# A change to a kernel

A Trainium2 kernel in raw Bass. Each change is traced through the code before it is run; then its result is given, and at the end why.

## The inputs

From the reference program:

~~~python
kernel_name = 'mk_gnn_resnorm_d2_gnn_r32_3bb84b'
~~~

The reference program's inputs, by name, type and shape:

~~~text
x: float32 [256, 768]
src: int32 [4096]
dst: int32 [4096]
L0_gnn_W1: float32 [768, 6144]
L0_gnn_a_src1: float32 [8, 768]
L0_gnn_a_dst1: float32 [8, 768]
L0_gnn_b1: float32 [6144]
L0_gnn_W2: float32 [6144, 768]
L0_gnn_a_src2: float32 [1, 768]
L0_gnn_a_dst2: float32 [1, 768]
L0_gnn_b2: float32 [768]
L1_gnn_W1: float32 [768, 1024]
L1_gnn_a_src1: float32 [4, 256]
L1_gnn_a_dst1: float32 [4, 256]
L1_gnn_b1: float32 [1024]
L1_gnn_g1: float32 [1024]
L1_gnn_be1: float32 [1024]
L1_gnn_Wr1: float32 [768, 1024]
L1_gnn_br1: float32 [1024]
L1_gnn_W2: float32 [1024, 768]
L1_gnn_a_src2: float32 [1, 768]
L1_gnn_a_dst2: float32 [1, 768]
L1_gnn_b2: float32 [768]
L1_gnn_g2: float32 [768]
L1_gnn_be2: float32 [768]
L1_gnn_Wr2: float32 [1024, 768]
L1_gnn_br2: float32 [768]
~~~

## The kernel

This version passes the check below. Parts that the changes do not touch are left out, as marked.

~~~python
from contextlib import ExitStack
import concourse.bass as bass
from concourse import mybir
ALU = mybir.AluOpType
ACT = mybir.ActivationFunctionType
F32 = mybir.dt.float32
F32R = mybir.dt.float32r
BF16 = mybir.dt.bfloat16
I32 = mybir.dt.int32
P = 128
N = 256
NT = N // P
D = 768
KD = D // P
H0 = 8
H1, C1 = 4, 256
HC = H1 * C1
KH = HC // P
E = 4096
ET = E // P
BANK = 512
SLOPE = 0.2
EPS = 1e-5
FAR = -1.0e30
CH = KD
RG = 3
POOL_CH = CH
DVE_CH = CH - POOL_CH
FIRST = 1
PHASES = 2 * H0
A_CONV2, A_GAT1A, A_GAT1B, A_GAT2 = H0, H0 + 1, H0 + 2, H0 + 3
HH = H1 // 2
HW = HH * C1
def block1_plan():
# ... lines 35 to 38 left out
    used0 = CH * PHASES
    def group(what, part, k, width, who, slots, used):
# ... lines 41 to 45 left out
        for m, (slot, need) in enumerate(zip(slots, used)):
# ... lines 47 to 50 left out
            plan.append(dict(what=what, part=part, k=k + m, width=width, raw_group=g, raw_at=m * width,
                             first=m == 0, chunks=len(slots), free=free, full=16 * loads[g],
# ... lines 53 to 56 left out
    slots_w = CH * D // HW
    wide = 4 * KD
    for i in range(0, wide, 3):
        slots, needs = [], []
        for j in range(i, i + 3):
            slots.append(j % slots_w)
            if j < slots_w:
                needs.append(used0 - CH + (HW * (j + 1) - 1) // D + 1)
            else:
                needs.append(used0 + j - slots_w + 1)
        half, k = divmod(i, KD)
        group("W1" if half < 2 else "Wr1", half % 2, k, HW, "dve" if i in (6, 9) else "pool", slots, needs)
    for i in range(0, 2 * KH, 2):
        slots, needs = [], []
        for j in (i, i + 1):
            slot = (j + 4) % CH
            slots.append(slot)
            if j < CH:
# ... lines 75 to 77 left out
            else:
                needs.append(used0 + wide + j - CH + 1)
        group("W2" if i < KH else "Wr2", 0, i % KH, D, "dve" if i in (6, 12) else "pool", slots, needs)
    return plan
def build_gnn(nc, x, src, dst, b0_W1, b0_as1, b0_ad1, b0_b1, b0_W2, b0_as2, b0_ad2, b0_b2,
# ... lines 83 to 85 left out
    wide_chunks = 2 * KD
    ctx = ExitStack()
    with ctx:
        def sb(name, shape, dt=F32):
            return ctx.enter_context(nc.sbuf_tensor(name, shape, dt))
        def sem(name):
            return ctx.enter_context(nc.semaphore(name))
        x_sb = sb("x_sb", [P, NT, D])
        xT_hi = sb("xT_hi", [P, KD, N], F32R)
        xT_lo = sb("xT_lo", [P, KD, N], F32R)
        counts = sb("counts", [P, NT, N])
        far = sb("far", [P, NT, N])
        ident = sb("ident", [P, P])
        zeros = sb("zeros", [P, BANK], BF16)
# ... lines 100 to 105 stand in the diff
        att = sb("att", [P, 2 * HC])
        hs = sb("hs", [P, NT * HC])
        h_hi = sb("h_hi", [P, NT * HC], F32R)
        h_lo = sb("h_lo", [P, NT * HC], F32R)
        pT_hi = sb("pT_hi", [P, H1, NT, N], F32R)
# ... lines 111 to 116 left out
        e2 = sb("e2", [P, H1, NT, N])
        b1_plus = sb("b1_plus", [P, H0 * KD])
        b1_minus = sb("b1_minus", [P, H0 * KD])
        b1_rows = sb("b1_rows", [H0 * KD, P])
# ... lines 121 to 142 left out
        half = sb("half", [P, 1])
        hot_homes = [t.bitcast(BF16) for t in (am[:].rearrange("p a b c -> p (a b c)"),
                                               z[:], rows_hc[:, 0:2, :].rearrange("p a c -> p (a c)"),
                                               rows_hc[:, 2:4, :].rearrange("p a c -> p (a c)"))]
        per_home = ET // len(hot_homes)
# ... lines 148 to 154 stand in the diff
        NAT_AT = [0, 6 * BANK]
        X1T_AT = [3 * BANK, 5 * BANK]
        X1T_PARTS = [4, KD]
        H1_PART = KH // 2
# ... lines 159 to 164 stand in the diff
        chunk_used = sem("chunk_used")
        first_loaded = sem("first_loaded")
        x_loaded = sem("x_loaded")
        b2_loaded = sem("b2_loaded")
        edges_loaded = sem("edges_loaded")
# ... lines 170 to 173 left out
        zeros_set = sem("zeros_set")
        consts = sem("consts")
        iota_ready = sem("iota_ready")
        xT_ps = sem("xT_ps")
# ... lines 178 to 186 stand in the diff
        b1_ready = sem("b1_ready")
        xb_done = sem("xb_done")
        hs_done = sem("hs_done")
        h_lo0_done = sem("h_lo0_done")
# ... lines 191 to 251 left out
        FIRST_PHASE = 0
# ... lines 253 to 258 left out
        def split_hi(eng, p, c, reused=True):
            if p is FIRST_PHASE and c == 0:
                eng.wait_ge(first_loaded, 16)
            elif c % 2 == 0 or p is FIRST_PHASE and c == 1:
                eng.wait_ge(raw_full[c // 2], 16 * p + 16)
            if reused:
                eng.wait_ge(chunk_used, CH * p + c - CH + 1)
            eng.activation(slot_hi(c), raw_chunk(c), ACT.Copy).then_inc(hi_done, 1)
        def lo_count(p, c):
            if c < POOL_CH and not (p is FIRST_PHASE and c < FIRST):
# ... lines 269 to 272 left out
        def split_lo(eng, p, c):
            eng.wait_ge(hi_done, CH * p + c + 1)
            eng.tensor_tensor(slot_lo(c), raw_chunk(c), slot_hi(c).bitcast(F32), ALU.subtract)\
               .then_inc(lo_count(p, c)[0], 1)
        def split_hi1(eng, q):
            if q["first"]:
# ... lines 279 to 326 left out
        def projected(h):
            return CH if isinstance(h, int) and h == 0 else 2 * CH * h
        def late(a):
            return a - H0
        def before_late(a):
            return before(a) - 2 * H0
# ... lines 333 to 342 left out
        def h1T_at(half_at, i):
            return (4 + 2 * i + half_at) * BANK
# ... lines 345 to 352 left out
        WT_AT = [T_AT, 2 * BANK]
# ... lines 354 to 364 left out
        def _(sp):
            w1 = b0_W1.rearrange("(k p) (h c) -> p k h c", p=P, c=D)
            w2 = b0_W2.rearrange("(h k p) c -> p h k c", p=P, k=KD)
# ... lines 368 to 386 left out
            sp.wait_ge(counted, NT)
# ... lines 388 to 391 left out
            with sp.Fori(2, H0) as h:
                load_phase(2 * h - 1, w1_of(h))
                load_phase(2 * h, w2_of(h - 1))
            load_phase(PHASES - 1, w2_of(H0 - 1))
            views = {"W1": b1_W1, "Wr1": b1_Wr1, "W2": b1_W2, "Wr2": b1_Wr2}
            for q in plan:
                if not q["first"]:
# ... lines 399 to 414 left out
        def _(pool):
            pool.memset(half[:, :], -0.5).then_inc(half_set, 1)
            pool.memset(zeros[:, :], 0.0).then_inc(zeros_set, 1)
            pool.memset(ident[:, :], 0.0).then_inc(consts, 1)
            pool.wait_ge(consts, 1)
# ... lines 420 to 425 stand in the diff
                for i in tiles:
                    pool.wait_ge(h_hi_done, 2 * a + i + 1)
                    pool.tensor_tensor(feat(h_lo, a, i), summed(a, i), feat(h_hi, a, i).bitcast(F32),
                                       ALU.subtract).then_inc(h_lo_done, 1)
# ... lines 430 to 438 left out
            for i in range(NT):
                pool.tensor_tensor(x_sb[:, i, :], x_sb[:, i, :], rows_d[:, 3, :], ALU.add).then_inc(xb_done, 1)
            with pool.Fori(1, H0) as h:
                head(h)
            def inverse_root(n, i):
                pool.wait_ge(ve_done, NT * n + i + 1)
                pool.tensor_tensor(rstd[:, i:i + 1], ve[:, i:i + 1], half[:, :], ALU.pow).then_inc(rstd_done, 1)
                if n == 2:
                    pool.wait_ge(rstd_done, NT * n + i + 1)
                    pool.tensor_tensor(rstd[:, i:i + 1], rstd[:, i:i + 1], rz[:, i:i + 1], ALU.mult)\
                        .then_inc(rstd_scaled, 1)
                    pool.wait_ge(rstd_scaled, i + 1)
                if (n, i) in ON_ACT:
                    pool.wait_ge(rstd_done, NT * n + i + 1)
                    pool.wait_ge(minus_mean_done, ON_ACT.index((n, i)) + 1)
                    pool.tensor_tensor(offset[:, i:i + 1], minus_mean[:, i:i + 1], rstd[:, i:i + 1], ALU.mult)\
# ... lines 455 to 478 left out
            pool.tensor_tensor(rows_d[:, 2, :], rows_d[:, 2, :], rows_d[:, 3, :], ALU.add).then_inc(be_added, 1)
# ... lines 480 to 483 left out
            for i in range(NT):
                pool.tensor_tensor(shift(i), x_sb[:, i, :], rows_d[:, 2, :], ALU.add).then_inc(shifted, 1)
# ... lines 486 to 497 left out
            pool.tensor_tensor(y1, y1, rows_d[:, 1, :], ALU.mult).then_inc(scaled, 1)
# ... lines 499 to 501 left out
        def _(act):
            def load_att(n, a_src, a_dst, width, reused=True):
                if reused:
                    act.wait_ge(a_dst_done, 2 * n)
                for half_at, v in ((0, a_src), (1, a_dst)):
                    act.dma_start(att[:, half_at * width:(half_at + 1) * width], v.partition_broadcast(P))\
                       .then_inc(att_loaded, 16)
            def att_row(t, h):
                return t[bass.ds(h, 1), :]
            act.wait_ge(half_set, 1)
            act.activation(rstd[:, 0:1], half[:, :], ACT.Exp)
# ... lines 513 to 528 stand in the diff
                        act.wait_ge(tile0_done, tile0)
                    elif i == 0 or tile0 is not None:
                        act.wait_ge(chunk_used, chunks)
                    act.activation(feat(hs, a, i), source_at(a, i), ACT.Copy).then_inc(hs_done, 1)
            def projected_hi(h):
                act.wait_ge(a_dst_done, 2 * h + 2)
                for i in range(NT):
                    act.activation(feat(h_hi, h, i), source_at(h, i), ACT.Copy).then_inc(h_hi_done, 1)
            def features_hi(a, tiles=range(NT)):
                for i in tiles:
# ... lines 539 to 542 left out
                    act.activation(feat(h_hi, a, i), summed(a, i), ACT.Copy).then_inc(h_hi_done, 1)
            def layer_norm(n, i, to, t):
                act.wait_ge(offset_done, ON_ACT.index((n, i)) + 1)
                act.activation(to, t, ACT.Identity, bias=offset[:, i:i + 1], scale=rstd[:, i:i + 1])\
                   .then_inc(act_normed, 1)
            y = [z[:, i * D:(i + 1) * D] for i in range(NT)]
            def exps(a):
                act.wait_ge(bias_done, 2 * a + 2)
                for k in range(first_head(a), first_head(a) + heads_of(a)):
                    for i in range(NT):
                        c = 2 * k + i
                        act.activation(e1[:, k, i, :], am[:, k, i, :], ACT.Exp, bias=bias1[:, c:c + 1])\
                           .then_inc(exps_done, 1)
                        act.activation(e2[:, k, i, :], am[:, k, i, :], ACT.Exp, bias=bias2[:, c:c + 1],
                                       scale=SLOPE).then_inc(exps_done, 1)
            def exps0(h):
                act.wait_ge(bias_done, 2 * h + 2)
                for i in (1, 0):
                    act.activation(e1[:, 0, i, :], am_at(i), ACT.Exp, bias=bias1[:, i:i + 1]).then_inc(e_done, 1)
                    act.activation(am_at(i), am_at(i), ACT.Exp, bias=bias2[:, i:i + 1], scale=SLOPE)\
                       .then_inc(e_done, 1)
            def weights_hi(a):
                for k in range(heads_of(a)):
                    act.wait_ge(pT_ps, pT_before(a) + k + 1)
                    at = pT_at(a, k)
                    act.activation(pT_hi[:, first_head(a) + k, :, :].rearrange("p j n -> p (j n)"),
                                   ps[:, at:at + 2 * N], ACT.Copy).then_inc(pT_hi_done, 1)
            def weights_tiles_hi(a):
                for i in range(NT):
                    act.wait_ge(wt_ps, tiles_before(a) + i + 1)
                    act.activation(*weights_tile(pT_hi, i), ACT.Copy).then_inc(wt_hi_done, 1)
            def elu(h):
                for q in range(3):
                    act.wait_ge(agg_done, 3 * h + q + 1)
                    for c in range(2):
                        t = 2 * q + c
                        at = elu_at(h, q) + c * N
                        act.activation(z[:, t * N:(t + 1) * N], ps[:, at:at + N], ACT.Relu,
                                       bias=b1_minus[:, bass.ds(KD * h + t, 1)], scale=-1.0).then_inc(elu_relu, 1)
# ... lines 582 to 587 left out
            def elu_hi(h, q):
                act.wait_ge(z_done, 6 * h + 2 * q + 2)
                at = elu_at(h, q)
                act.activation(zT_hi[:, 2 * q:2 * q + 2, :].rearrange("p k n -> p (k n)"),
                               ps[:, at:at + 2 * N], ACT.Copy, bias=-1.0).then_inc(z_hi_done, 1)
            def att_for(h, last=False):
                if last:
                    load_att(h, b0_as2[0:1, :], b0_ad2[0:1, :], D)
                else:
                    load_att(h, att_row(b0_as1, h), att_row(b0_ad1, h), D)
            def softmax_and_elu(h, last=False):
# ... lines 599 to 601 left out
                for c in range(4):
                    split_hi(act, 2 * h + 1, c)
                weights_hi(h)
                for c in (4, 5):
                    split_hi(act, 2 * h + 1, c)
                elu(h)
            def head(h, last=False):
# ... lines 609 to 618 stand in the diff
            split_hi(act, 2, 3)
            weights_hi(0)
            act.wait_ge(b1_ready, 2)
            elu(0)
            split_hi(act, 2, 4)
            split_hi(act, 2, 5)
            softmax_and_elu(1)
            with act.Fori(2, H0 - 1) as h:
                head(h)
            head(H0 - 1, last=True)
            act.wait_ge(xb_done, NT)
            act.dma_start(rows_d[:, 3, :], b1_br2.partition_broadcast(P)).then_inc(rows_loaded, 16)
            def chunks_hi(first, end):
                for q in plan[first:end]:
                    split_hi1(act, q)
            for i in range(NT):
                features_copy(A_CONV2, CH * PHASES, tile0=1, tiles=(i,))
# ... lines 636 to 638 left out
            load_att(A_GAT1A, b1_as1.rearrange("h c -> (h c)"), b1_ad1.rearrange("h c -> (h c)"), HC)
# ... lines 640 to 643 left out
            for i in range(NT):
                for part in range(2):
                    act.wait_ge(x1T_ps, 2 * i + part + 1)
                    act.activation(*x1T_part(xT_hi, i, part), ACT.Copy).then_inc(x1T_hi_done, 1)
            features_copy(A_GAT1A, None, tile0=2, tiles=(0,))
            chunks_hi(9, 14)
            features_copy(A_GAT1A, plan[KD - 1]["n"] + 1, tile0=2, tiles=(1,))
# ... lines 651 to 654 left out
            features_copy(A_GAT1B, plan[2 * KD - 1]["n"] + 1)
# ... lines 656 to 668 left out
            def h1_hi(half_at, i):
                act.wait_ge(h1T_ps, NT * half_at + i + 1)
                act.activation(*h1T_part(zT_hi, half_at, i), ACT.Copy).then_inc(h1T_hi_done, 1)
# ... lines 672 to 681 left out
            features_copy(A_GAT2, plan[4 * KD + KH - 1]["n"] + 1, tile0=3, tiles=(1,))
# ... lines 683 to 690 left out
        def _(pe):
            def pieces(i):
                return ((0, BANK, 0), (BANK, D, BANK)) if i == 0 else ((0, N, D), (N, D, 2 * BANK))
            def product(at, i, lhs_hi, lhs_lo, w_hi, w_lo, start, stop, bank2_wait=None, piece=None):
                last = None
                for n, (a, b) in enumerate(three(lhs_hi, lhs_lo, w_hi, w_lo)):
                    for lo, hi, to in pieces(i) if piece is None else pieces(i)[piece:piece + 1]:
                        if to == 2 * BANK and n == 0 and bank2_wait is not None:
                            pe.wait_ge(*bank2_wait)
                        last = pe.matmul(ps[:, at + to:at + to + hi - lo], a, b[:, lo:hi],
                                         start=start and n == 0 and to != D,
                                         stop=stop and n == PASSES - 1, skip_group_check=True)
# ... lines 703 to 707 left out
            def keep_warm(times, at):
                for _ in range(times):
                    pe.matmul(ps[:, at:at + BANK], zeros[:, 0:P], zeros[:, :], start=True, stop=True)
            def project_chunk(p, h, c, loop=False, at=PROJ):
                chunk(p, c)
                for i in range(NT):
                    by_piece = c == 0 and i == 1 and loop
                    for piece in (0, 1) if by_piece else (None,):
                        wait = (z_lo_done, 3 * h - 2) if by_piece else None
                        last = product(at, i, node_tile(xT_hi, c, i), node_tile(xT_lo, c, i),
                                       slot_hi(c), slot_lo(c), c == 0, c == CH - 1, wait, piece=piece)
# ... lines 719 to 727 left out
            def scores(a):
                pe.wait_ge(a_src_done, before(a) + 2 * heads_of(a))
                for k in range(heads_of(a)):
                    for j in range(NT):
                        c, at = 2 * (first_head(a) + k) + j, s_at(a, k) + j * P
                        last = pe.transpose(ps[:, at:at + P], a_s[:, c:c + 1].to_broadcast([P, P]), ident[:, :])
                last.then_inc(scores_bc, 1)
            def weights(a):
                for k in range(heads_of(a)):
# ... lines 737 to 740 left out
                    t = e2 if scaled_late(a) else am
                    for j in range(NT):
                        for i in range(NT):
                            at = pT_at(a, k) + j * N + i * P
                            last = pe.transpose(ps[:, at:at + P], t[:, first_head(a) + k, i, j * P:(j + 1) * P],
                                                ident[:, :])
                    last.then_inc(pT_ps, 1)
            def weights_tiles(a):
                for i in range(NT):
                    pe.wait_ge(p_done, before(a) + i + 1)
                    for j in range(NT):
                        last = pe.transpose(ps[:, WT_AT[i] + j * P:WT_AT[i] + (j + 1) * P],
                                            e2[:, 0, i, j * P:(j + 1) * P], ident[:, :])
                    last.then_inc(wt_ps, 1)
            def aggregate_T(h):
                pe.wait_ge(h_lo0_done, 2 * h + 2)
                pe.wait_ge(pT_lo_done, h + 1)
                for q in range(3):
                    for c in range(2):
                        ch = (2 * q + c) * P
                        at = elu_at(h, q) + c * N
                        for j in range(NT):
                            f = [feat(t, 0, j)[:, ch:ch + P] for t in (h_hi, h_lo)]
                            for n, (a, b) in enumerate(three(*f, pT_hi[:, 0, j, :], pT_lo[:, 0, j, :])):
                                last = pe.matmul(ps[:, at:at + N], a, b,
                                                 start=c == 0 and j == 0 and n == 0,
                                                 stop=j == NT - 1 and n == PASSES - 1, skip_group_check=True)
                    last.then_inc(agg_done, 1)
            def aggregate(a):
                pe.wait_ge(h_lo_done, 2 * late(a) + 2)
                for i in range(NT):
                    pe.wait_ge(wt_lo_done, tiles_before(a) + i + 1)
                    for j in range(NT):
                        w = [t[:, 0, j, i * P:(i + 1) * P] for t in (pT_hi, pT_lo)]
                        for n, (l, r) in enumerate(three(*w, feat(h_hi, a, j), feat(h_lo, a, j))):
                            for lo, hi in ((0, BANK), (BANK, D)):
# ... lines 777 to 779 left out
            pe.wait_ge(zeros_set, 1)
            keep_warm(8, PROJ)
            pe.wait_ge(consts, 2)
            pe.wait_ge(x_loaded, 16)
# ... lines 784 to 814 stand in the diff
            def clear_acc(b):
                pe.matmul(ps[:, ACC + b * BANK:ACC + (b + 1) * BANK], zeros[:, 0:P], zeros[:, :],
                          start=True, stop=False, skip_group_check=True)
            pe.wait_ge(h_lo0_done, NT)
# ... lines 819 to 823 left out
            def rest_of_head(h):
                for c in range(CH):
# ... lines 826 to 833 left out
            with pe.Fori(2, H0) as h:
                for c in range(CH):
                    project_chunk(2 * h - 1, h, c, loop=True)
                rest_of_head(h)
            def last_accumulate(c, i, piece=None):
                return product(ACC, i, node_tile(zT_hi, c, i), node_tile(zT_lo, c, i), slot_hi(c), slot_lo(c),
                               False, c == CH - 1, piece=piece)
            for c in range(CH):
                if c % 2 == 0:
                    pe.wait_ge(z_lo_done, 3 * (H0 - 1) + c // 2 + 1)
# ... lines 844 to 846 left out
            for c in range(CH):
                last_accumulate(c, 1, piece=1)
            pe.wait_ge(hs_done, 2 * late(A_CONV2) + 1)
            for c in range(CH):
                last_accumulate(c, 1, piece=0).then_inc(chunk_used, 1)
            pe.wait_ge(z_lo_done, 3 * H0)
# ... lines 853 to 861 left out
            def transpose_x1(i):
# ... lines 863 to 866 left out
                for k in range(KD):
                    at = X1T_AT[i] + k * P
                    last = pe.transpose(ps[:, at:at + P], x_sb[:, i, k * P:(k + 1) * P], ident[:, :])
# ... lines 870 to 873 left out
            def wide_product(q, at, tiles=range(NT)):
                pe.wait_ge(lo_by[q["who"]], q["lo"])
                k, w = q["k"], q["ring_at"]
                for i in tiles:
                    to = at + i * HC + q["part"] * HW
                    for n, (a, b) in enumerate(three(node_tile(xT_hi, k, i), node_tile(xT_lo, k, i),
                                                     ring_hi[:, w:w + HW], ring_lo[:, w:w + HW])):
                        last = pe.matmul(ps[:, to:to + HW], a, b, start=k == 0 and n == 0,
                                         stop=k == KD - 1 and n == PASSES - 1)
                if NT - 1 in tiles:
                    last.then_inc(chunk_used, 1)
                elif k == KD - 1:
# ... lines 886 to 891 left out
            w1a, w1b, wr1a, wr1b = (plan[n * KD:(n + 1) * KD] for n in range(4))
# ... lines 893 to 903 left out
            def aggregate_half(a):
                pe.wait_ge(h_lo_done, 2 * late(a) + 2)
                pe.wait_ge(pT_lo_done, pT_before(a) + HH)
                for i in range(NT):
                    for k in range(HH):
                        for j in range(NT):
                            f = [feat(t, a, j)[:, k * C1:(k + 1) * C1] for t in (h_hi, h_lo)]
                            w = [t[:, first_head(a) + k, j, i * P:(i + 1) * P] for t in (pT_hi, pT_lo)]
                            for n, (l, r) in enumerate(three(*w, *f)):
                                to = i * HC + (a - A_GAT1A) * HW + k * C1
                                last = pe.matmul(ps[:, to:to + C1], l, r, start=k == 0 and j == 0 and n == 0,
                                                 stop=j == NT - 1 and n == PASSES - 1, skip_group_check=True)
                    last.then_inc(nat_done, 1)
            for q in wr1a:
# ... lines 918 to 921 left out
                wide_product(q, 4 * BANK)
            def transpose_h1(half_at, i):
                pe.wait_ge(h1_done, NT * half_at + i + 1)
                for k in range(H1_PART):
                    at = h1T_at(half_at, i) + k * P
                    ch = i * HC + (half_at * H1_PART + k) * P
                    last = pe.transpose(ps[:, at:at + P], z[:, ch:ch + P], ident[:, :])
                last.then_inc(h1T_ps, 1)
            for q in wr1b:
# ... lines 931 to 937 left out
                wide_product(q, 4 * BANK)
            w2 = plan[4 * KD:4 * KD + KH]
            wr2 = plan[4 * KD + KH:]
# ... lines 941 to 962 left out
            for q in wr2[:H1_PART]:
                if q["k"] == 1:
                    scores(A_GAT2)
                for i in range(NT):
                    if q["k"] == H1_PART - 1 and i == 1:
                        weights_tiles(A_GAT2)
                    last = narrow_product(q, 3 * BANK, i)
                last.then_inc(chunk_used, 1)
            aggregate(A_GAT2)
            for q in wr2[H1_PART:]:
                last = narrow_product(q, 3 * BANK, 0)
            last.then_inc(tile0_done, 1)
            for q in wr2[H1_PART:]:
                last = narrow_product(q, 3 * BANK, 1, piece=1)
            last.then_inc(own_bank_done, 1)
            pe.wait_ge(r2_added, 1)
            for q in wr2[H1_PART:]:
                narrow_product(q, 3 * BANK, 1, piece=0).then_inc(chunk_used, 1)
        @block.vector
        def _(dve):
# ... lines 983 to 1007 stand in the diff
                junk = (e1, e2)[half_at][:].rearrange("p a b c -> p (a b c)")
                for i in tiles:
                    if half_at == 0 and in_block0(a):
                        dve.wait_ge(chunk_used, projected(a))
                    elif half_at == 0:
                        dve.wait_ge(hs_done, 2 * late(a) + i + 1)
                    of = source_at(a, i) if in_block0(a) else feat(hs, a, i)
                    for k in range(first_head(a), first_head(a) + n):
                        at = (k * NT + i) * w if n > 1 else i * D
                        dve.tensor_tensor_reduce(junk[:, at:at + w],
# ... lines 1018 to 1020 left out
                                                 ALU.mult, ALU.add, t[:, 2 * k + i:2 * k + i + 1])\
                           .then_inc(done, 1)
            def add_b2(i):
                dve.tensor_tensor(summed(A_GAT2, i), feat(hs, A_GAT2, i), rows_d[:, 0, :], ALU.add)\
# ... lines 1025 to 1040 left out
            def maxima(a):
                upto = before(a) + 2 * heads_of(a)
                first = first_head(a)
                small = slice(2 * first, 2 * (first + heads_of(a)))
                dve.wait_ge(a_dst_done, upto)
                dve.wait_ge(scores_bc, a + 1)
                dve.tensor_scalar(a_d2[:, small], a_d[:, small], SLOPE, None, ALU.mult)
                for k in range(heads_of(a)):
                    for i in range(NT):
                        c = 2 * (first + k) + i
                        dve.tensor_tensor_reduce(am[:, first + k, i, :], ps[:, s_at(a, k):s_at(a, k) + N],
                                                 far[:, i, :], 1.0, -3.0e38, ALU.add, ALU.max, mx[:, c:c + 1])\
                           .then_inc(masked, 1)
                dve.wait_ge(masked, upto)
                dve.tensor_tensor(zc[:, small], mx[:, small], a_d[:, small], ALU.add).then_inc(top_done, 1)
                dve.wait_ge(top_done, late(a) + 1)
                dve.scalar_tensor_tensor(mm[:, small], zc[:, small], SLOPE, zc[:, small], ALU.mult, ALU.max)\
# ... lines 1058 to 1061 left out
            def normalise(a):
                def greater(g, k, i):
                    dve.wait_ge(exps_done, 2 * before_late(a) + 4 * k + 2 * (i + 1))
                    dve.tensor_tensor(e1[:, g, i, :], e1[:, g, i, :], e2[:, g, i, :], ALU.max)\
                       .then_inc(emax_done, 1)
                by_tile = heads_of(a) == 1
                for k in range(heads_of(a)):
# ... lines 1069 to 1071 left out
                    for i in range(NT):
# ... lines 1073 to 1076 left out
                        dve.scalar_tensor_tensor(e2[:, g, i, :], e1[:, g, i, :], 1.0, counts[:, i, :], ALU.mult,
                                                 ALU.mult, accum_out=zsum[:, c:c + 1]).then_inc(p_done, 1)
# ... lines 1079 to 1084 left out
            def masked_maxima(h):
                for i in range(NT):
                    dve.tensor_tensor_reduce(am_at(i), ps[:, S_AT:S_AT + N], far[:, i, :], 1.0, -3.0e38,
                                             ALU.add, ALU.max, ps[:, TOP_AT + i:TOP_AT + i + 1]).then_inc(masked, 1)
# ... lines 1089 to 1092 left out
                dve.scalar_tensor_tensor(cap1[:, :], top, -SLOPE, d, ALU.mult, ALU.add).then_inc(cap_done, 1)
                dve.scalar_tensor_tensor(cap2[:, :], top, -1.0, d, ALU.mult, ALU.subtract).then_inc(cap_done, 1)
                dve.wait_ge(cap_done, 2 * h + 2)
                dve.scalar_tensor_tensor(bias1[:, 0:NT], top, -1.0, cap1[:, :], ALU.mult, ALU.min)\
                   .then_inc(bias_done, 1)
                dve.scalar_tensor_tensor(bias2[:, 0:NT], top, -SLOPE, cap2[:, :], ALU.mult, ALU.min)\
# ... lines 1099 to 1104 left out
            def normalised(h):
                for n, i in enumerate((1, 0)):
# ... lines 1107 to 1109 left out
                    dve.scalar_tensor_tensor(am_at(i), am_at(i), 1.0, counts[:, i, :], ALU.mult, ALU.mult,
# ... lines 1111 to 1113 left out
                for i in range(NT):
                    dve.tensor_scalar(am[:, 0, i, :], am_at(i), rz[:, i:i + 1], None, ALU.mult)\
# ... lines 1116 to 1128 left out
            def weights_tiles_lo(a):
                for i in range(NT):
                    dve.wait_ge(wt_hi_done, tiles_before(a) + i + 1)
                    to, transposed = weights_tile(pT_lo, i)
                    dve.tensor_tensor(to, transposed, weights_tile(pT_hi, i)[0].bitcast(F32), ALU.subtract)\
# ... lines 1134 to 1139 stand in the diff
                        at = elu_at(h, q) + c * N
# ... lines 1141 to 1148 stand in the diff
                at = elu_at(h, q)
                hi = zT_hi[:, 2 * q:2 * q + 2, :].rearrange("p k n -> p (k n)")
                dve.scalar_tensor_tensor(zT_lo[:, 2 * q:2 * q + 2, :].rearrange("p k n -> p (k n)"),
                                         ps[:, at:at + 2 * N], -1.0, hi.bitcast(F32), ALU.add, ALU.subtract)\
# ... lines 1153 to 1167 stand in the diff
                projected_lo(h)
                normalised(h)
                weights_lo(h)
                elu(h)
            dve.wait_ge(scores_bc, 1)
# ... lines 1173 to 1178 left out
            with dve.Fori(2, H0) as h:
                softmax_and_elu(h)
            def layer_mean(n, i, parts):
# ... lines 1182 to 1184 left out
                if (n, i) in ON_ACT:
                    dve.tensor_scalar(minus_mean[:, i:i + 1], mv[:, i, 0:1], -1.0, None, ALU.mult)\
                       .then_inc(minus_mean_done, 1)
                if n == 2:
                    dve.tensor_scalar(ve[:, i:i + 1], mv[:, i, 1:2], rz2[:, i:i + 1], EPS, ALU.mult, ALU.add)\
                       .then_inc(ve_done, 1)
                else:
                    dve.tensor_scalar(ve[:, i:i + 1], mv[:, i, 1:2], EPS, None, ALU.add).then_inc(ve_done, 1)
# ... lines 1193 to 1211 left out
            for i in range(NT):
                dve.wait_ge(nat_done, i + 1)
                dve.scalar_tensor_tensor(y[i], ps[:, NAT_AT[i]:NAT_AT[i] + D], rz[:, i:i + 1], x_sb[:, i, :],
                                         ALU.mult, ALU.add).then_inc(biased, 1)
# ... lines 1216 to 1218 left out
            dve.tensor_scalar(x_sb[:, 1, :], y[1], mv[:, 1, 0:1], rstd[:, 1:2], ALU.subtract, ALU.mult)\
# ... lines 1220 to 1228 left out
            def residual(half_at):
                dve.wait_ge(chunk_used, plan[(3 + half_at) * KD - 1]["n"] + 1)
                dve.wait_ge(h_lo_done, 2 * late(A_GAT1A + half_at) + 2)
                for i in range(NT):
                    at = 4 * BANK + i * HC + half_at * HW
                    dve.tensor_tensor(hs[:, at - 4 * BANK:at - 4 * BANK + HW], ps[:, at:at + HW],
                                      rows_hc[:, 3, columns(half_at)], ALU.add).then_inc(r_added, 1)
# ... lines 1236 to 1246 left out
            def biased_half(half_at, i):
                a = A_GAT1A + half_at
                dve.wait_ge(nat_done, 2 * NT + i + 1 - NT * (1 - half_at))
                for k in range(first_head(a), first_head(a) + HH):
                    dve.scalar_tensor_tensor(y1[i][:, k * C1:(k + 1) * C1],
                                             ps[:, i * HC + k * C1:i * HC + (k + 1) * C1],
                                             rz[:, 2 * k + i:2 * k + i + 1], rows_hc[:, 0, k * C1:(k + 1) * C1],
                                             ALU.mult, ALU.add).then_inc(biased, 1)
# ... lines 1255 to 1262 left out
            def h1_half(half_at, i):
                cols, n = columns(half_at), NT * half_at + i + 1
                t = y1[i][:, cols]
                dve.scalar_tensor_tensor(t, t, mv[:, i, 0:1], rows_hc[:, 1, cols],
                                         ALU.subtract, ALU.mult).then_inc(norm1, 1)
                dve.wait_ge(norm1, n)
                dve.wait_ge(rstd_done, NT + i + 1)
                dve.scalar_tensor_tensor(t, t, rstd[:, i:i + 1], rows_hc[:, 2, cols],
                                         ALU.mult, ALU.add).then_inc(norm2, 1)
# ... lines 1272 to 1274 left out
                dve.scalar_tensor_tensor(t, t, 0.0, hs[:, at:at + HW], ALU.max, ALU.add).then_inc(h1_done, 1)
# ... lines 1276 to 1302 left out
            dve.tensor_tensor(rz2[:, :], rz[:, 0:NT], rz[:, 0:NT], ALU.mult).then_inc(rz2_done, 1)
# ... lines 1304 to 1310 left out
            for i in range(NT):
# ... lines 1312 to 1319 left out
                else:
                    dve.wait_ge(scaled, 1)
                    dve.tensor_tensor(y[i], y[i], shift(i), ALU.add).then_inc(norm2, 1)
# ... lines 1323 to 1342 left out
            for cols in OUT_HALVES:
                dve.tensor_scalar(x_sb[:, 1, cols], y[1][:, cols], mv[:, 1, 0:1], rstd[:, 1:2],
                                  ALU.subtract, ALU.mult).then_inc(out_ready, 1)
# ... lines 1346 to 1363 left out
~~~

## The check

Each version is built for the chip and then run in the instruction-level simulator with its race detector on. The run must end, and the outputs must be finite and agree with the reference within bounds. A version can fail by a data race, a semaphore race, a deadlock, NaN or inf, wrong values, a read of memory that it has not written, or a refusal by the build. The simulator fills memory that was never written with NaN and refuses most reads of bytes that still belong to an earlier tile.

## Change 1, to the kernel above

~~~diff
--- before.py
+++ after.py
@@ -100,6 +100,8 @@
         iota = sb("iota", [P, N], BF16)
         edges = sb("edges", [P, 2, ET], I32)
         edges_f = sb("edges_f", [P, 2, ET])
+        self_i = sb("self_i", [P, NT], I32)
+        self_f = sb("self_f", [P, NT])
         raw = sb("raw", [P, RG, 2 * D])
         ring_hi = sb("ring_hi", [P, CH * D], F32R)
         ring_lo = sb("ring_lo", [P, CH * D], F32R)
@@ -148,7 +150,13 @@
         def hot(t, which):
             at = ((t % per_home) * 2 + which) * N
             return hot_homes[t // per_home][:, at:at + N]
+        spare = e2[:].rearrange("p a b c -> p (a b c)")[:, NT * D:].bitcast(BF16)
+        self_home = spare[:, 0:NT * N]
+        ident_b = spare[:, NT * N:NT * N + P]
+        def ramp(t):
+            return hot(t, 0) if t < ET else self_home[:, (t - ET) * N:(t - ET + 1) * N]
         iota_i = hs[:, 0:N].bitcast(I32)
+        ramp_sum = hs[:, N:(1 + NT) * N]
         ps = ctx.enter_context(nc.psum_tensor("ps", [P, 8 * BANK], F32))
         PROJ, ACC = 0, 3 * BANK
         S_AT, T_AT = 6 * BANK, 7 * BANK
@@ -159,6 +167,12 @@
         ELU_AT = [2 * BANK, 6 * BANK, 7 * BANK]
         AM_AT = [T_AT, S_AT + N]
         TOP_AT = T_AT + N
+        XT_AT = 0
+        B1_AT = 6 * BANK
+        COUNT_AT = [6 * BANK, 6 * BANK + N]
+        iota_ps = ps[:, T_AT:T_AT + N]
+        ACT_RAMPS = 20
+        COUNT_HALF = 16
         raw_full = [sem(f"raw_full{g}") for g in range(RG)]
         hi_done = sem("hi_done")
         lo_by = {"pool": sem("lo_pool"), "dve": sem("lo_dve")}
@@ -178,9 +192,18 @@
         xT_hi_done = sem("xT_hi_done")
         xT_lo_done = sem("xT_lo_done")
         edges_cast = sem("edges_cast")
+        iota_cast = sem("iota_cast")
+        self_ready = sem("self_ready")
+        self_cast = sem("self_cast")
+        ident_cast = sem("ident_cast")
+        ramp_biased = sem("ramp_biased")
         hot_done = sem("hot_done")
+        ramp_act_done = sem("ramp_act_done")
+        ramp_dve_done = sem("ramp_dve_done")
         counted = sem("counted")
-        counts_copied = sem("counts_copied")
+        ramps_copied = sem("ramps_copied")
+        bends_done = sem("bends_done")
+        edge_counts_done = sem("edge_counts_done")
         counts_done = sem("counts_done")
         far_done = sem("far_done")
         b1_ps = sem("b1_ps")
@@ -420,6 +443,7 @@
             pool.affine_select(out=ident[:, :], in_=ident[:, :], compare_op=ALU.not_equal, fill=1.0,
                                base=0, pattern=[[-1, P]], channel_multiplier=1).then_inc(consts, 1)
             pool.iota(iota_i, pattern=[[1, N]], base=0, channel_multiplier=0).then_inc(iota_ready, 1)
+            pool.iota(self_i[:, :], pattern=[[-P, NT]], base=1, channel_multiplier=-1).then_inc(self_ready, 1)
             for c in range(FIRST, POOL_CH):
                 split_lo(pool, FIRST_PHASE, c)
             def features_lo(a, tiles=range(NT)):
@@ -513,16 +537,30 @@
             act.dma_start(edges[:, 0, :], src.rearrange("(p t) -> p t", p=P)).then_inc(edges_loaded, 16)
             act.dma_start(edges[:, 1, :], dst.rearrange("(p t) -> p t", p=P)).then_inc(edges_loaded, 16)
             act.dma_start(b1_rows[:, :], b0_b1.rearrange("(t p) -> t p", p=P)).then_inc(b1_loaded, 16)
-            load_att(0, b0_as1[0:1, :], b0_ad1[0:1, :], D, reused=False)
+            def ramps(first, end):
+                for t in range(first, end):
+                    bias = edges_f[:, 0, t:t + 1] if t < ET else self_f[:, t - ET:t - ET + 1]
+                    act.activation(ramp(t), iota[:, :], ACT.Relu, bias=bias).then_inc(ramp_act_done, 1)
             for b in range(3):
                 act.wait_ge(xT_ps, b + 1)
                 act.activation(xT_hi[:, 2 * b:2 * b + 2, :].rearrange("p k n -> p (k n)"),
-                               ps[:, (5 + b) * BANK:(6 + b) * BANK], ACT.Copy).then_inc(xT_hi_done, 1)
+                               ps[:, XT_AT + b * BANK:XT_AT + (b + 1) * BANK], ACT.Copy).then_inc(xT_hi_done, 1)
                 if b == 0:
                     split_hi(act, FIRST_PHASE, 0, reused=False)
-            for c in range(1, CH):
-                split_hi(act, FIRST_PHASE, c, reused=False)
+            load_att(0, b0_as1[0:1, :], b0_ad1[0:1, :], D, reused=False)
+            split_hi(act, FIRST_PHASE, 1, reused=False)
+            act.wait_ge(iota_cast, 2)
+            act.wait_ge(self_cast, 1)
+            ramps(ET, ET + NT)
+            act.wait_ge(ramp_biased, 1)
+            ramps(0, 6)
+            split_hi(act, FIRST_PHASE, 2, reused=False)
+            split_hi(act, FIRST_PHASE, 3, reused=False)
+            ramps(6, 10)
+            split_hi(act, FIRST_PHASE, 4, reused=False)
+            split_hi(act, FIRST_PHASE, 5, reused=False)
             act.dma_start(rows_d[:, 3, :], b0_b2.partition_broadcast(P)).then_inc(b2_loaded, 16)
+            ramps(10, 16)
             def features_copy(a, chunks, tile0=None, tiles=range(NT)):
                 for i in tiles:
                     if i == 0 and tile0 is not None:
@@ -609,10 +647,21 @@
                 for c in range(CH):
                     split_hi(act, 2 * h, c)
                 softmax_and_elu(h, last)
-            for c in range(CH):
+            for c in (0, 1):
+                split_hi(act, 1, c)
+            ramps(16, ACT_RAMPS)
+            for c in range(2, CH):
                 split_hi(act, 1, c)
             projected_hi(0)
             att_for(1)
+            for i in range(NT):
+                act.wait_ge(counted, i + 1)
+                act.activation(ramp_sum[:, i * N:(i + 1) * N], ps[:, COUNT_AT[i]:COUNT_AT[i] + N], ACT.Copy)\
+                   .then_inc(ramps_copied, 1)
+            for i in range(NT):
+                act.wait_ge(edge_counts_done, i + 1)
+                act.activation(counts[:, i, :], ps[:, COUNT_AT[i]:COUNT_AT[i] + N], ACT.Copy)\
+                   .then_inc(counts_done, 1)
             for c in (0, 1, 2):
                 split_hi(act, 2, c)
             exps0(0)
@@ -784,31 +833,44 @@
             for b in range(3):
                 for k in (2 * b, 2 * b + 1):
                     for i in range(NT):
-                        at = 5 * BANK + k * N + i * P
+                        at = XT_AT + k * N + i * P
                         last = pe.transpose(ps[:, at:at + P], x_sb[:, i, k * P:(k + 1) * P], ident[:, :])
                 last.then_inc(xT_ps, 1)
             pe.wait_ge(b1_loaded, 16)
-            pe.transpose(ps[:, BANK:BANK + H0 * KD], b1_rows[:, :], ident[0:H0 * KD, 0:H0 * KD])\
+            pe.transpose(ps[:, B1_AT:B1_AT + H0 * KD], b1_rows[:, :], ident[0:H0 * KD, 0:H0 * KD])\
               .then_inc(b1_ps, 1)
             for c in range(CH):
                 if c % 2 == 0:
                     pe.wait_ge(xT_lo_done, c // 2 + 1)
                 project_chunk(FIRST_PHASE, 0, c, at=ACC)
-            def count_edges():
+            def count_edges(first, end):
+                for t in range(first, end):
+                    pe.wait_ge(hot_done, t + 1)
+                    if t < ACT_RAMPS:
+                        pe.wait_ge(ramp_act_done, NT + t + 1)
+                    else:
+                        pe.wait_ge(ramp_dve_done, t - ACT_RAMPS + 1)
+                    for i in range(NT):
+                        last = pe.matmul(ps[:, COUNT_AT[i]:COUNT_AT[i] + N], hot(t, 1)[:, i * P:(i + 1) * P],
+                                         ramp(t), start=t == 0 and i == 0, stop=t == ET - 1, skip_group_check=True)
+                        if t == ET - 1:
+                            last.then_inc(counted, 1)
+            def count_loops():
+                pe.wait_ge(ident_cast, 1)
+                pe.wait_ge(ramp_act_done, NT)
                 for i in range(NT):
-                    for t in range(ET):
-                        if i == 0 and t % per_home == 0:
-                            pe.wait_ge(hot_done, 2 * (t + per_home))
-                        last = pe.matmul(ps[:, (6 + i) * BANK:(6 + i) * BANK + N], hot(t, 1)[:, i * P:(i + 1) * P],
-                                         hot(t, 0), start=t == 0, stop=t == ET - 1)
-                    last.then_inc(counted, 1)
+                    pe.matmul(ps[:, COUNT_AT[i]:COUNT_AT[i] + N], ident_b, ramp(ET + i),
+                              start=False, stop=False, skip_group_check=True)
             for c in range(CH):
-                if c == 0:
+                if c == 2:
                     pe.wait_ge(b1_ready, 2)
-                if c == 2:
-                    count_edges()
+                    count_edges(0, COUNT_HALF)
                 if c == 3:
-                    pe.wait_ge(counts_copied, 2)
+                    count_loops()
+                    count_edges(COUNT_HALF, ET)
+                if c == 4:
+                    pe.wait_ge(far_done, NT)
+                    pe.wait_ge(counts_done, NT)
                     scores(0)
                 project_chunk(1, 1, c)
             weights(0)
@@ -983,25 +1045,37 @@
             def input_lo(b):
                 dve.wait_ge(xT_hi_done, b + 1)
                 dve.tensor_tensor(xT_lo[:, 2 * b:2 * b + 2, :].rearrange("p k n -> p (k n)"),
-                                  ps[:, (5 + b) * BANK:(6 + b) * BANK],
+                                  ps[:, XT_AT + b * BANK:XT_AT + (b + 1) * BANK],
                                   xT_hi[:, 2 * b:2 * b + 2, :].rearrange("p k n -> p (k n)").bitcast(F32),
                                   ALU.subtract).then_inc(xT_lo_done, 1)
             dve.wait_ge(iota_ready, 1)
-            dve.tensor_copy(iota[:, :], iota_i).then_inc(edges_cast, 1)
+            dve.tensor_copy(iota_ps, iota_i).then_inc(iota_cast, 1)
+            dve.tensor_copy(iota[:, :], iota_i).then_inc(iota_cast, 1)
+            dve.wait_ge(self_ready, 1)
+            dve.tensor_copy(self_f[:, :], self_i[:, :]).then_inc(self_cast, 1)
+            dve.wait_ge(consts, 2)
+            dve.tensor_copy(ident_b, ident[:, :]).then_inc(ident_cast, 1)
+            dve.wait_ge(edges_loaded, 32)
+            dve.tensor_copy(edges_f[:, :, :], edges[:, :, :]).then_inc(edges_cast, 1)
+            dve.wait_ge(edges_cast, 1)
+            dve.tensor_scalar(edges_f[:, 0, :], edges_f[:, 0, :], -1.0, 1.0, ALU.mult, ALU.add)\
+               .then_inc(ramp_biased, 1)
             input_lo(0)
             split_lo(dve, FIRST_PHASE, 0)
             input_lo(1)
             input_lo(2)
-            dve.wait_ge(edges_loaded, 32)
-            dve.tensor_copy(edges_f[:, :, :], edges[:, :, :]).then_inc(edges_cast, 1)
             dve.wait_ge(b1_ps, 1)
-            dve.tensor_scalar(b1_plus[:, :], ps[:, BANK:BANK + H0 * KD], 1.0, None, ALU.add).then_inc(b1_ready, 1)
-            dve.tensor_scalar(b1_minus[:, :], ps[:, BANK:BANK + H0 * KD], -1.0, None, ALU.mult).then_inc(b1_ready, 1)
-            dve.wait_ge(edges_cast, 2)
+            dve.tensor_scalar(b1_plus[:, :], ps[:, B1_AT:B1_AT + H0 * KD], 1.0, None, ALU.add).then_inc(b1_ready, 1)
+            dve.tensor_scalar(b1_minus[:, :], ps[:, B1_AT:B1_AT + H0 * KD], -1.0, None, ALU.mult)\
+               .then_inc(b1_ready, 1)
+            dve.wait_ge(iota_cast, 1)
+            dve.wait_ge(ramp_biased, 1)
             for t in range(ET):
-                for which in range(2):
-                    dve.tensor_scalar(hot(t, which), iota[:, :], edges_f[:, which, t:t + 1], None,
-                                      ALU.is_equal).then_inc(hot_done, 1)
+                dve.tensor_scalar(hot(t, 1), iota_ps, edges_f[:, 1, t:t + 1], None, ALU.is_equal)\
+                   .then_inc(hot_done, 1)
+                if t >= ACT_RAMPS:
+                    dve.tensor_scalar(ramp(t), iota_ps, edges_f[:, 0, t:t + 1], 0.0, ALU.add, ALU.max)\
+                       .then_inc(ramp_dve_done, 1)
             def dots(a, t, half_at, done, tiles=range(NT)):
                 n = heads_of(a)
                 w, row = (C1, HC) if n > 1 else (D, D)
@@ -1134,6 +1208,8 @@
                        .then_inc(wt_lo_done, 1)
             def elu(h):
                 for q in range(3):
+                    if q >= 1:
+                        elu_lo(h, q - 1)
                     dve.wait_ge(elu_exp, 3 * h + q + 1)
                     for c in range(2):
                         t = 2 * q + c
@@ -1141,8 +1217,6 @@
                         dve.scalar_tensor_tensor(ps[:, at:at + N], ps[:, at:at + N],
                                                  b1_plus[:, bass.ds(KD * h + t, 1)], z[:, t * N:(t + 1) * N],
                                                  ALU.add, ALU.max).then_inc(z_done, 1)
-                    if q >= 1:
-                        elu_lo(h, q - 1)
                 elu_lo(h, 2)
             def elu_lo(h, q):
                 dve.wait_ge(z_hi_done, 3 * h + q + 1)
@@ -1153,15 +1227,19 @@
                    .then_inc(z_lo_done, 1)
             both_dots(0)
             for i in range(NT):
-                dve.wait_ge(counted, i + 1)
-                dve.tensor_copy(counts[:, i, :], ps[:, (6 + i) * BANK:(6 + i) * BANK + N]).then_inc(counts_copied, 1)
-            dve.wait_ge(counts_copied, NT)
-            for i in range(NT):
-                loops = counts[:, i, i * P:(i + 1) * P]
-                dve.tensor_tensor(loops, loops, ident[:, :], ALU.add).then_inc(counts_done, 1)
+                at = COUNT_AT[i]
+                dve.wait_ge(ramps_copied, NT)
+                dve.scalar_tensor_tensor(ps[:, at + 1:at + N], ramp_sum[:, i * N:(i + 1) * N - 1], -2.0,
+                                         ps[:, at + 1:at + N], ALU.mult, ALU.add).then_inc(bends_done, 1)
+                dve.wait_ge(bends_done, i + 1)
+                dve.tensor_tensor(ps[:, at + 2:at + N], ps[:, at + 2:at + N], ramp_sum[:, i * N:(i + 1) * N - 2],
+                                  ALU.add).then_inc(edge_counts_done, 1)
+            dve.wait_ge(edge_counts_done, NT)
             dve.wait_ge(counts_done, NT)
-            dve.tensor_scalar(far[:, :, :], counts[:, :, :], 0.0, FAR, ALU.is_equal, ALU.mult).then_inc(far_done, 1)
-            dve.wait_ge(far_done, 1)
+            for i in range(NT):
+                dve.tensor_scalar(far[:, i, :], ps[:, COUNT_AT[i]:COUNT_AT[i] + N], 0.0, FAR, ALU.is_equal, ALU.mult)\
+                   .then_inc(far_done, 1)
+            dve.wait_ge(far_done, NT)
             def softmax_and_elu(h):
                 dots0(h)
                 masked_maxima(h)
~~~

### Trace

1. The diff, hunk by hunk.
 - Tensors: `self_i` I32 [P,2], `self_f` F32 [P,2], 16 bytes per partition more.
 - Views: `spare` = `e2` from float `NT*D`=1536, as BF16. `self_home` takes 512 bf16, `ident_b` 128. `ramp(t)` is `hot(t,0)` or `self_home`. `ramp_sum` = `hs[:, 256:768]`.
 - PSUM: `XT_AT`=0 (banks 0-2), `B1_AT` bank 6, `COUNT_AT`=[3072, 3328] (both halves of bank 6), `iota_ps` bank 7.
 - Semaphores: ten new ones (`iota_cast` to `edge_counts_done`), and `counts_copied` goes.
 - Pool: one more iota. ACT: ramps, moved `load_att`, reordered splits, PSUM copies. PE: moved transposes, `count_edges`, `count_loops`. DVE: setup, ramps, `elu` order, second differences, `far`.

2. Arithmetic of the idea. ramp_t(n) = relu(n + 1 - src). The accumulated R(n) = sum of ramps, and count(n) = R(n) - 2R(n-1) + R(n-2). relu(n+1-s) is 0 for n<s, 1 at n=s, 2 at s+1. At n=s+1 the result is 2-2=0 and at s+2 it is 3-4+1=0. Column 0 keeps R(0)=count(0). Column 1 is R(1)-2R(0). Correct. Ramp values reach 256, and 256 is exact in bf16 (8 significant bits cover integers to 256). Sums stay far below 2^24.

3. Self loops. `self_i` iota has base 1, pattern [[-P,NT]], multiplier -1, so it holds 1 - p - 128i. ramp(ET+i)[p,n] = relu(n+1-(p+128i)). The matmul with the identity adds row p a ramp for source p+128i in tile i. That matches the removed `loops` addition. Do `src` and `dst` keep their roles? The lhsT is `hot(t,1)`, the dst one-hot, and the moving operand is the src side, as before.

4. Memory of `e2`. It has 4·2·256=2048 floats, so `[1536:]` is 512 floats = 1024 bf16. Needed: 512+128=640. In bounds. Who else writes `e2` at this time? `dots` uses `(e1, e2)[half_at]` as junk: block 0 writes `at = i*D`, width D, floats 0..1535. That is disjoint from 1536 up. The hot homes are `am`, `z` and `rows_hc` parts: am 2048 floats = 4096 bf16, z should be 2048 floats, and `rows_hc[:,0:2]` 2048. There are 4 homes, per_home 8, and 8·2·256=4096 bf16. This fits.

5. `hs` in block 0. `iota_i` is `hs[:,0:256]`, `ramp_sum` 256..767. Does `features_copy` or block 0 write `hs`? In block 0 `source_at` is PSUM, and `projected_hi` writes `h_hi`. `features_copy` is printed only for A_CONV2 onward. Closed by `feat(hs, a, i)` being written only there.

6. ACT's early steps. `xT_ps` arrives per b. XT copies read banks 0-2. PE writes transposes to `XT_AT + k*N + i*P`: b=0 bank 0, b=1 bank 1, b=2 bank 2. `keep_warm(8, PROJ)` writes bank 0 on PE before, in order. DVE `input_lo(b)` reads bank b after ACT, by `xT_hi_done`.

7. Phase 0 goes at `ACC`=1536, banks 3, 4, 5: `pieces(0)` covers 0..767 and `pieces(1)` 768..1535. So ACC spans banks 3-5. The XT banks 0-2 are disjoint, and the earlier version had XT at 5-7. Phase 1 projects at PROJ, banks 0-2. `project_chunk(1,1,0)` with start=True writes bank 0 after `input_lo(0)` has read it: phase 0 c=0 waits `xT_lo_done` 1, c=2 waits 2, c=4 waits 3. So all reads are done before phase 1. `xT_lo_done` 3 closes banks 0-2.

8. b1: the transpose goes to bank 6 column 0..47, and DVE reads it for `b1_plus`/`b1_minus`. The count starts in bank 6 at c==2 after `b1_ready` 2. Formerly bank 1 required the wait at c==0; bank 6 needs it at c==2, where it stands. DVE writing `iota_ps` is in bank 7, whereas b1 is in bank 6. PE next uses bank 7 (T_AT) when? `weights(0)` puts pT at `pT_at(0,k)`, and ELU_AT[2] is 7*BANK. `scores(0)` writes `s_at`, bank 6 presumably S_AT. `iota_ps` is read by DVE hot/ramps until t=31. PE at c==4 has waited `far_done`, after everything in DVE's order. Bank 7 is untouched by PE before that.

9. DVE reads `iota_ps` after its own write: `iota_cast` counts 2, and the DVE loop waits `iota_cast` ≥ 1. The first increment is from `iota_ps`. Could the second copy's increment meet ≥1 before the first? Both are on DVE, a strict FIFO, with completion increments in order. Does the race detector object? Earlier code such as `dve.wait_ge(masked, upto)` waits on its own engine's increments, and here `bends_done, i+1` does too. The wait follows both copies, so value 1 is a partial wait on one engine's in-order increments. Fine.

10. `edges_cast`: previously 2, now 1, waited ≥1 before the in-place rewrite of `edges_f[:,0,:]`. ACT reads `edges_f` after `ramp_biased` 1, DVE likewise. The dst half `edges_f[:,1]` comes from the cast already waited. `ramp(t)` on DVE is max(iota + bias, 0) with bias 1-src. Two scalar operands, a pointer and an immediate, are of fp32. Legal.

11. ACT ramps: `iota[:, :]` bf16, values 0..255 exact, with `iota_cast` 2. `self_f` waited by `self_cast` 1. Relu with scale 1 and bias gives an exact integer in bf16. `hot` writes into `am`, `z`, `rows_hc`: does ACT write `am` before the counting ends? `exps0(0)` writes `am_at(i)` in PSUM (`AM_AT`, banks 7 and 6). `normalised` writes `am[:,0,i,:]` from DVE; this is home 0, t<8, read by PE. DVE reaches it after `counts_done` NT, which follows the count.

12. Does `z` get written by `elu(0)` on ACT while PE reads hots? ACT has waited `counted` before its copies. Good. `rows_d` is separate from `rows_hc`.

13. `load_att(0)` is now issued after XT copies; `both_dots(0)` waits somewhere left out on `att_loaded`. No writer conflict, `reused=False`. `att_for(1)` waits `a_dst_done` 2.

14. Deadlock trace. ACT order: split 0, att, split 1, wait iota/self, ramps(32,34), `ramp_biased`, ramps 0-5, splits 2,3, ramps 6-9, splits 4,5, ramps 10-15, phase 1 splits 0,1, ramps 16-19, splits 2..5, `projected_hi(0)` (needs `a_dst_done` 2), `att_for(1)`, then `counted`. DVE needs: `edges_loaded` 32, whose DMAs are issued first by ACT. `input_lo(0)` needs xT_hi. `split_lo(0)` needs hi. `b1_ps` needs PE after transposes and b1 DMA. Then hots, unconditional. `both_dots(0)` waits `chunk_used` 6. Phase 0 on PE completes without the hots. Split phase 1 c=0 waits chunk_used 1. PE c=2 waits ramps 0..15 and hots, ACT has issued ramps to 15. At c=3: `count_loops` plus ramps 16-19, ACT places these after split(1,0),(1,1), which need only phase 0. DVE ramps 20-31 come before `both_dots`. PE c=4 waits `far_done` 2, needing DVE after `both_dots(0)` and `counts_done`. ACT's `counts_done` needs `edge_counts_done`, DVE's needs `ramps_copied`, ACT's needs `projected_hi(0)`, needing `a_dst_done` from `both_dots(0)`. Before it ACT does split_hi(1, c) for c to 5: `chunk_used` ≥ 6+5-6+1=6. Satisfied by phase 0. Raw loads for phase 1 depend on raw consumption: RG=3 groups, freed by lo counts. `split_lo` for phase 1 is on Pool. No cycle. The sp load has a `counted` wait for `rows_hc` or similar, at line 387, between the left-out lines 368-386 and 388-391: `sp.wait_ge(counted, NT)`. What sits before it includes presumably phase 0, 1 and 2. `split_hi(2, …)` comes after counted in ACT anyway.

15. `counted` value: `last.then_inc` at t=31 for each i, giving 1 then 2. The wait `counted, i+1` on tile i matches the order. ACT reading bank 6 at `COUNT_AT[0]` with `counted` ≥1 while PE still runs the i=1, t=31 matmul to the other half of the same bank: is it a collision? Held open for the next step.

16. The bank question. ACT's first read of columns 3072..3327 follows `counted` ≥ 1, which PE's i=0, t=31 matmul raises. The i=1, t=31 matmul then writes 3328..3583, also bank 6, on all four quadrants, and no wait separates them. In the removed code the tiles were in banks 6 and 7. On the chip timing may hide this pair, since ACT also does other work first.
 The second pair is tighter. DVE i=0 raises `edge_counts_done` to 1. ACT is parked on `act.wait_ge(edge_counts_done, i + 1)` and then reads bank 6 at 3072..3327. DVE goes on to i=1: `ramps_copied` ≥ 2 already holds, so `ps[:, at + 1:at + N]` at 3329..3583 is read and written at once, in bank 6. Nothing orders the ACT read against the DVE bend of tile 1. The Trainium skill's PSUM page says ScalarE and VectorE on one bank and quadrant collide even at disjoint columns.

17. Does any line separate them? DVE's `dve.wait_ge(counts_done, NT)` stands after the whole loop, so it protects `far` only. Its `ramps_copied, NT` protects the bends from ACT's first copies only. ACT's wait is for one tile. Unclosed.

18. `elu` on DVE: `elu_lo(h, q-1)` waits `z_hi_done`, fed by `elu_hi(q-1)`, which needs `z_done` of q-1 only. ACT's placement is left out, and no cycle shows in the printed lines.

19. Weighing: values, bounds and semaphore counts trace correctly. The fault is two engines in bank 6: PE against ACT after `counted` 1, and ACT's first `counts` copy against DVE's i=1 bend. The forecast is a PSUM bank conflict reported as a race, with remaining doubt over whether disjoint columns of one bank are reported.

Verdict before the run: it fails with a data race (chance of passing: 35 in 100).

### Result

The version failed with a data race.

~~~text
PsumBankConflict: PSUM bank conflict (core 0): Activation READ(ps) and the earlier PE WRITE(ps) both use PSUM bank 6, partitions 0-31, and nothing orders them: the earlier instruction is PE instruction #195 and engine Activation is only synchronized with PE instructions through #194.
Prior Instruction I-1285 :  PE Matmult out=[dt.float32@ps_set+3328:[[4096, 128], [1, 256]]] in=[dt.bfloat16@rows_hc_set+7680:[[8192, 128], [1, 256]], dt.bfloat16@rows_hc_set+8064:[[8192, 128], [1, 128]]] start_tensor_calc=False stop_tensor_calc=True tile_size=(128, 128) tile_position=(0, 0)  update:S[counted]++1
Current Instruction I-478 : ACT Activation wait:S[counted]>=1 out=[dt.float32@hs_set+256:[[2048, 128], [1, 256]]] in=[dt.float32@ps_set+3072:[[4096, 128], [1, 256]], 0, 1, 0] func=ActivationFunctionType.Copy  update:S[ramps_copied]++1
~~~

## Why change 1 failed

Another version passed the same check. Against the failing version:

~~~diff
--- before.py
+++ after.py
@@ -654,14 +654,8 @@
                 split_hi(act, 1, c)
             projected_hi(0)
             att_for(1)
-            for i in range(NT):
-                act.wait_ge(counted, i + 1)
-                act.activation(ramp_sum[:, i * N:(i + 1) * N], ps[:, COUNT_AT[i]:COUNT_AT[i] + N], ACT.Copy)\
-                   .then_inc(ramps_copied, 1)
-            for i in range(NT):
-                act.wait_ge(edge_counts_done, i + 1)
-                act.activation(counts[:, i, :], ps[:, COUNT_AT[i]:COUNT_AT[i] + N], ACT.Copy)\
-                   .then_inc(counts_done, 1)
+            act.wait_ge(counted, NT)
+            act.activation(ramp_sum, ps[:, COUNT_AT[0]:COUNT_AT[0] + NT * N], ACT.Copy).then_inc(ramps_copied, 1)
             for c in (0, 1, 2):
                 split_hi(act, 2, c)
             exps0(0)
@@ -869,8 +863,7 @@
                     count_loops()
                     count_edges(COUNT_HALF, ET)
                 if c == 4:
-                    pe.wait_ge(far_done, NT)
-                    pe.wait_ge(counts_done, NT)
+                    pe.wait_ge(counts_done, 1)
                     scores(0)
                 project_chunk(1, 1, c)
             weights(0)
@@ -1226,20 +1219,18 @@
                                          ps[:, at:at + 2 * N], -1.0, hi.bitcast(F32), ALU.add, ALU.subtract)\
                    .then_inc(z_lo_done, 1)
             both_dots(0)
-            for i in range(NT):
-                at = COUNT_AT[i]
-                dve.wait_ge(ramps_copied, NT)
-                dve.scalar_tensor_tensor(ps[:, at + 1:at + N], ramp_sum[:, i * N:(i + 1) * N - 1], -2.0,
-                                         ps[:, at + 1:at + N], ALU.mult, ALU.add).then_inc(bends_done, 1)
-                dve.wait_ge(bends_done, i + 1)
-                dve.tensor_tensor(ps[:, at + 2:at + N], ps[:, at + 2:at + N], ramp_sum[:, i * N:(i + 1) * N - 2],
-                                  ALU.add).then_inc(edge_counts_done, 1)
-            dve.wait_ge(edge_counts_done, NT)
-            dve.wait_ge(counts_done, NT)
-            for i in range(NT):
-                dve.tensor_scalar(far[:, i, :], ps[:, COUNT_AT[i]:COUNT_AT[i] + N], 0.0, FAR, ALU.is_equal, ALU.mult)\
-                   .then_inc(far_done, 1)
-            dve.wait_ge(far_done, NT)
+            bank = ps[:, COUNT_AT[0]:COUNT_AT[0] + NT * N].rearrange("p (i n) -> p i n", n=N)
+            sums = ramp_sum.rearrange("p (i n) -> p i n", n=N)
+            dve.wait_ge(ramps_copied, 1)
+            dve.scalar_tensor_tensor(bank[:, :, 1:N], sums[:, :, 0:N - 1], -2.0, bank[:, :, 1:N],
+                                     ALU.mult, ALU.add).then_inc(bends_done, 1)
+            dve.wait_ge(bends_done, 1)
+            dve.tensor_tensor(bank[:, :, 2:N], bank[:, :, 2:N], sums[:, :, 0:N - 2], ALU.add)\
+               .then_inc(edge_counts_done, 1)
+            dve.wait_ge(edge_counts_done, 1)
+            dve.tensor_scalar(far[:, :, :], bank, 0.0, FAR, ALU.is_equal, ALU.mult).then_inc(far_done, 1)
+            dve.tensor_copy(counts[:, :, :], bank).then_inc(counts_done, 1)
+            dve.wait_ge(far_done, 1)
             def softmax_and_elu(h):
                 dots0(h)
                 masked_maxima(h)
~~~

`COUNT_AT = [6 * BANK, 6 * BANK + N]` puts both count tiles in bank 6. At t=31 PE issues the tile 0 matmul (`counted` becomes 1), then the tile 1 matmul at `ps_set+3328` (`counted` becomes 2).

ACT's first copy waits only `act.wait_ge(counted, i + 1)`, here 1, and reads columns 3072 to 3327. Nothing orders it against PE #195, which is the message's pair. The columns are disjoint, but by the message and the Trainium skill's PSUM page the rule goes by bank and 32-partition quadrant.

In the passing kernel the tiles stood at `(6 + i) * BANK`, so the same `counted, i + 1` wait faced a different bank.

The repair is a cure. `act.wait_ge(counted, NT)` covers both matmuls before one copy. `bends_done`, `edge_counts_done`, `far` and `counts` then all come from DVE. PE's `counts_done, 1` precedes `scores(0)` and replaces waits whose counts no longer exist.

The hazard is real on the chip: that page gives error 1004 and wrong data when the accesses overlap. For this pair, overlap depends on when ACT arrives, and it arrives late, after `projected_hi(0)` (not run).

The trace in hindsight. The forecast was right. Step 16 decided it, after step 15 counted `counted` as 1 then 2: it names exactly the reported pair.



Step 16's second pair, ACT's tile 0 `counts` copy against DVE's tile 1 bend in bank 6, was not reported because the run stopped first. It is likely a fault too. The passing version does not have it, since `dve.tensor_copy(counts[:, :, :], bank)` moved that copy to DVE.

The result settles step 19's doubt: disjoint columns of one bank are reported. Step 4's size of `z`, step 8's `s_at` ("presumably"), step 14's sp loads and step 18's ACT placement rested on left-out lines or a guess.

To carry over. When a change packs two PSUM tiles that had separate banks into one bank, recheck every per-tile wait such as `i + 1`: a reader must be ordered, before or after, against every access that another engine makes to the whole bank in the same 32-partition quadrant, not only to its own columns.
